# A change to a kernel

A Trainium2 kernel in Tile for eight cores. Each change is traced through the code before it is run; then its result is given, and at the end why.

## The inputs

From the reference program:

~~~python
kernel_name = 'mk_adj_resnorm_d1_adj_r2_447996'
_drawn_inputs = setup_float32
def setup_float32(seed: int=0):
    np.random.seed(seed)
    _w = jnp.asarray
    def _rec_inputs():
        import jax
        import jax.numpy as jnp
        _gk = jax.random.key(0)
        x = -0.0001538 + 1 * jax.random.normal(jax.random.fold_in(_gk, 1), (32, 256, 384), jnp.float32)
        _a = jax.random.bernoulli(jax.random.fold_in(_gk, 2), 0.03125, (32, 256, 256))
        _a = jnp.logical_or(_a, jnp.swapaxes(_a, -1, -2))
        _a = jnp.logical_or(_a, jnp.eye(256, dtype=bool))
        _af = _a.astype(jnp.float32)
        _af = _af * jax.random.uniform(jax.random.fold_in(_gk, 3), (32, 256, 256), jnp.float32, 0.05, 4.42607)
        adj = _af
        return (x, adj)
    x, adj = _rec_inputs()
    def _L0_gnn_setup():
        import jax, jax.numpy as jnp
        import numpy as np
        NUM_HEADS = 12
        HIDDEN = 384
        HEAD = HIDDEN // NUM_HEADS
        SCALE = HIDDEN ** (-0.5)
        key = jax.random.key(0)
        ks = jax.random.split(key, 8)
        B, N = (16, 256)
        std = HIDDEN ** (-0.5)
        return {'x': jax.random.normal(ks[0], (B, N, HIDDEN), dtype=jnp.float32), 'encoding_bias': jax.random.normal(ks[1], (B, N, N), dtype=jnp.float32), 'Wq': jax.random.normal(ks[2], (HIDDEN, HIDDEN), dtype=jnp.float32) * std, 'Wk': jax.random.normal(ks[3], (HIDDEN, HIDDEN), dtype=jnp.float32) * std, 'Wv': jax.random.normal(ks[4], (HIDDEN, HIDDEN), dtype=jnp.float32) * std, 'bv': jax.random.normal(ks[5], (HIDDEN,), dtype=jnp.float32) * 0.01, 'Wo': jax.random.normal(ks[6], (HIDDEN, HIDDEN), dtype=jnp.float32) * std, 'bo': jax.random.normal(ks[7], (HIDDEN,), dtype=jnp.float32) * 0.01}
    _L0_gnn_all = _L0_gnn_setup()
    _L0_gnn_in = {k: v for k, v in _L0_gnn_all.items() if k in ('Wq', 'Wk', 'Wv', 'bv', 'Wo', 'bo')}
    del _L0_gnn_all
    return {'x': x, 'adj': adj, 'L0_gnn_Wq': _L0_gnn_in['Wq'], 'L0_gnn_Wk': _L0_gnn_in['Wk'], 'L0_gnn_Wv': _L0_gnn_in['Wv'], 'L0_gnn_bv': _L0_gnn_in['bv'], 'L0_gnn_Wo': _L0_gnn_in['Wo'], 'L0_gnn_bo': _L0_gnn_in['bo']}
def setup_float32(seed=0):
    import zlib
    import numpy as np
    out = dict(_drawn_inputs(seed))
    spreads = {}
    factors = {'L0_gnn_bv': 5.199, 'L0_gnn_bo': 5.737}
    for name, (base, spread) in spreads.items():
        noise = np.random.default_rng([zlib.crc32(name.encode()), seed]).standard_normal(out[name].shape)
        drawn = base * np.exp(spread * noise) if base else spread * noise
        out[name] = jnp.asarray(drawn.astype(out[name].dtype))
    for name, factor in factors.items():
        out[name] = (out[name] * factor).astype(out[name].dtype)
    return out
def setup_inputs():
    return {k: jnp.asarray(v).astype(jnp.bfloat16) for k, v in setup_float32(0).items()}
~~~

## The kernel

This version passes the check below.

~~~python
import concourse.bass as bass
from concourse import mybir
from concourse.libnrt import (
    PhysicalAddress,
    get_dma_mask_from_physical,
    logical_to_physical_core_id,
)
from concourse.masks import make_identity
BF16 = mybir.dt.bfloat16
F32 = mybir.dt.float32
ALU = mybir.AluOpType
AF = mybir.ActivationFunctionType
ENG = mybir.EngineType
N_CORES = 8
B, N, H = 32, 256, 384
WARM = 5
HEADS, HD = 12, 32
VW = HD + 2
E_HI, R_LO, R_HI = 1e13, 1e-30, 1e15
BPC = B // N_CORES
SCALE = H ** -0.5
EPS = 1e-5
def input_shard_spec():
    return {}
def bcast(ap, shape):
    return ap.broadcast_to(shape)
def kernel(tc, ins, outs):
    nc = tc.nc
    x, adj, out = ins["x"], ins["adj"], outs[0]
    w_in = {k: ins["L0_gnn_W" + k] for k in "qkvo"}
    with (
        tc.sbuf_pool(name="const", bufs=1) as const,
        tc.sbuf_pool(name="work", bufs=3) as work,
        tc.sbuf_pool(name="small", bufs=4) as small,
        tc.psum_pool(name="ps_s", bufs=1) as ps_s,
        tc.psum_pool(name="ps_o", bufs=1) as ps_o,
        tc.psum_pool(name="ps_m", bufs=3) as ps_m,
    ):
        ident = const.tile([128, 128], BF16, name="ident")
        make_identity(nc, ident[:])
        zero = const.tile([128, 512], BF16, name="zero")
        nc.vector.memset(zero[:], 0.0)
        mhalf = const.tile([128, 2], F32, name="mhalf")
        nc.gpsimd.memset(mhalf[:], -0.5)
        xa = const.tile([128, BPC, 2, H], BF16, name="xa")
        xs = [xa[:, b] for b in range(BPC)]
        xb = [const.tile([128, 2, H], BF16, name=f"xb{b}") for b in range(BPC)]
        adja = const.tile([128, BPC, 2, N], BF16, name="adja")
        adjs = [adja[:, b] for b in range(BPC)]
        recs = const.tile([128, BPC * 3, 8, 2], F32, name="recs")
        esum = const.tile([128, 2 * BPC], F32, name="esum")
        ajunk = const.tile([128, 2 * N], BF16, name="ajunk")
        okall = const.tile([128, N_CORES], F32, name="okall")
        okme = okall[:, 0:1]
        ones = const.tile([128, 1], F32, name="ones")
        nc.gpsimd.memset(okall[:], 1.0)
        nc.gpsimd.memset(ones[:], 1.0)
        wa = {k: const.tile([128, 3, H], BF16, name=f"w{k}") for k in "qkvo"}
        bvb = const.tile([128, H], BF16, name="bvb")
        bob = const.tile([128, H], BF16, name="bob")
        def load_w(eng, k, lo, hi):
            eng.dma_start(
                out=wa[k][:, lo:hi], in_=w_in[k][lo * 128 : hi * 128, :].rearrange("(o p) i -> p o i", p=128)
            )
        def load_x(eng, rank, lo, hi):
            eng.dma_start(
                out=xa[:, lo:hi],
                in_=x[rank * BPC + lo : rank * BPC + hi].rearrange("b (p t) h -> p b (t h)", t=2),
            )
        def load_adj(eng, rank, lo, hi):
            eng.dma_start(
                out=adja[:, lo:hi],
                in_=adj[rank * BPC + lo : rank * BPC + hi].rearrange("b (p t) m -> p b (t m)", t=2),
            )
        nc.gpsimd.dma_start(out=bvb[:], in_=ins["L0_gnn_bv"][:].unsqueeze(0).broadcast_to([128, H]))
        nc.gpsimd.dma_start(out=bob[:], in_=ins["L0_gnn_bo"][:].unsqueeze(0).broadcast_to([128, H]))
        for arm in tc.SwitchCoreId([ENG.SP, ENG.Activation], n=128):
            rank = arm.logical % 8
            load_x(nc.sync, rank, 0, 1)
            load_w(nc.scalar, "q", 0, 1)
            load_w(nc.sync, "k", 0, 1)
            load_adj(nc.scalar, rank, 0, 1)
            load_w(nc.sync, "q", 1, 3)
            load_w(nc.sync, "k", 1, 3)
            load_w(nc.sync, "v", 0, 3)
            load_x(nc.sync, rank, 1, 2)
            load_adj(nc.sync, rank, 1, 2)
            load_w(nc.sync, "o", 0, 3)
            load_x(nc.sync, rank, 2, BPC)
            load_adj(nc.sync, rank, 2, BPC)
        v1 = [const.tile([128, 2, HEADS, VW], BF16, name=f"v1{b}") for b in range(BPC)]
        for b in range(BPC):
            nc.gpsimd.memset(v1[b][:, 0, :, HD:VW], 1.0)
            nc.gpsimd.memset(v1[b][:, 1, :, HD : HD + 1], 1.0)
            nc.gpsimd.memset(v1[b][:, 1, :, HD + 1 : VW], 0.0)
        xT = [const.tile([128, 3, N], BF16, name=f"xT{b}") for b in range(BPC)]
        wT = const.tile([128, 4, 3, H], BF16, name="wT")
        E = [const.tile([128, 2 * N], BF16, name=f"E{b}") for b in range(BPC)]
        qk = {(b, g): const.tile([128, 2, N], BF16, name=f"qk{b}{g}") for b in range(BPC) for g in range(3)}
        rounds = [(b, [t]) for b in range(BPC) for t in range(2)]
        every = [const.tile([128, N_CORES, len(ts) * H], BF16, name=f"every{r}") for r, (b, ts) in enumerate(rounds)]
        wslot = {k: i for i, k in enumerate("qkvo")}
        def transpose_w(parts):
            pt = ps_m.tile([128, len(parts), 3, 128], BF16, name="pm")
            for i, (k, o) in enumerate(parts):
                for ic in range(3):
                    nc.tensor.transpose(pt[:, i, ic, :], wa[k][:, o, ic * 128 : (ic + 1) * 128], ident[:])
            def evacuate(copies):
                for i, (k, o) in enumerate(parts):
                    copies[i % len(copies)](out=wT[:, wslot[k], :, o * 128 : (o + 1) * 128], in_=pt[:, i])
            return evacuate
        def transpose_x(b):
            pt = ps_m.tile([128, 3, N], BF16, name="pm")
            for ic in range(3):
                for t in range(2):
                    nc.tensor.transpose(
                        pt[:, ic, t * 128 : (t + 1) * 128], xs[b][:, t, ic * 128 : (ic + 1) * 128], ident[:]
                    )
            return lambda copy: copy(out=xT[b][:], in_=pt[:])
        def adj_exp(b):
            pt = ps_m.tile([128, 2, 2, 128], BF16, name="pm")
            for s in range(2):
                for t in range(2):
                    nc.tensor.transpose(
                        pt[:, s, t, :],
                        adjs[b][:, t, :].rearrange("p (m s) -> p s m", s=2)[:, s, :],
                        ident[:],
                    )
            return lambda: nc.scalar.activation(
                out=E[b][:],
                in_=pt[:].rearrange("p a b c -> p (a b c)"),
                func=AF.Exp,
                accum_out=esum[:, b : b + 1],
            )
        def project_qk(b, g):
            pq = ps_m.tile([128, 2, N], F32, name="pm")
            for i in range(2):
                for ic in range(3):
                    nc.tensor.matmul(
                        pq[:, i, :],
                        lhsT=wT[:, i, ic, g * 128 : (g + 1) * 128],
                        rhs=xT[b][:, ic, :],
                        start=ic == 0,
                        stop=ic == 2,
                    )
            return lambda copy: copy(out=qk[b, g][:], in_=pq[:])
        def project_v(b, s):
            pv = ps_m.tile([128, H], F32, name="pm")
            for ic in range(3):
                nc.tensor.matmul(
                    pv[:],
                    lhsT=xT[b][:, ic, s * 128 : (s + 1) * 128],
                    rhs=wT[:, 2, ic, :],
                    start=ic == 0,
                    stop=ic == 2,
                )
            return lambda: nc.vector.tensor_tensor(
                out=v1[b][:, s, :, 0:HD],
                in0=pv[:].rearrange("p (h d) -> p h d", d=HD),
                in1=bvb[:].rearrange("p (h d) -> p h d", d=HD),
                op=ALU.add,
            )
        def scores(b, g):
            ss = [ps_s.tile([128, 2, 2, N], F32, name=f"s_ps{hp}") for hp in range(2)]
            for s in range(2):
                for j in range(4):
                    r = slice(32 * j, 32 * j + 32)
                    nc.tensor.matmul(
                        ss[j // 2][:, j % 2, s, :],
                        lhsT=qk[b, g][r, 1, s * 128 : (s + 1) * 128],
                        rhs=qk[b, g][r, 0, :],
                        start=True,
                        stop=True,
                        tile_position=(32 * j, 0),
                    )
            return ss
        def new_pair(name):
            return [work.tile([128, 2, 2, N], BF16, name=name, bufs=6) for _ in range(2)]
        def exponent(ss, p_sb, hp, n):
            nc.scalar.activation(
                out=p_sb[hp][:].rearrange("p a b c -> p (a b) c")[:, :, n],
                in_=ss[hp][:].rearrange("p a b c -> p (a b) c")[:, :, n],
                func=AF.Exp,
                scale=SCALE,
            )
        def weigh(b, p_sb, p_w, hp, n, eng=None):
            weights = E[b][:].rearrange("p (b c) -> p b c", b=2)[:, :, n].unsqueeze(1)
            (eng or nc.vector).tensor_tensor(
                out=p_w[hp][:, :, :, n],
                in0=p_sb[hp][:, :, :, n],
                in1=weights.broadcast_to([128, 2, 2, n.stop - n.start]),
                op=ALU.mult,
            )
        def attend(b, g, pws, ts, bank=None):
            if bank is None:
                bank = ps_o.tile([128, 512], F32, name="po")[:]
            po = bank[:, 0 : 8 * VW].rearrange("p (a b) -> p a b", b=VW)
            for j in range(4):
                for t in ts:
                    for s in range(2):
                        nc.tensor.matmul(
                            po[:, t * 4 + j, :],
                            lhsT=pws[j // 2][:, j % 2, s, t * 128 : (t + 1) * 128],
                            rhs=v1[b][:, s, g * 4 + j, :],
                            start=s == 0,
                            stop=s == 1,
                        )
            on = work.tile([128, 8, HD], BF16, name="on", bufs=3)
            r = slice(4 * ts[0], 4 * ts[-1] + 4)
            rec = recs[:, b * 3 + g, r]
            nc.vector.reciprocal(out=rec, in_=po[:, r, HD:VW])
            def normalize():
                nc.vector.tensor_tensor(
                    out=on[:, r],
                    in0=po[:, r, 0:HD],
                    in1=rec[:, :, 0:1].broadcast_to([128, 4 * len(ts), HD]),
                    op=ALU.mult,
                )
            return bank, on, normalize
        def transpose_o(b, g, bank, on, ts):
            pt = bank[:, 384:512].bitcast(BF16).rearrange("p (t n) -> p t n", t=2)
            for t in ts:
                nc.tensor.transpose(pt[:, t, :], on[:, 4 * t : 4 * t + 4, :].rearrange("p h d -> p (h d)"), ident[:])
            tt = slice(ts[0], ts[-1] + 1)
            return lambda copy: copy(out=oTs[b][:, tt, g, :], in_=pt[:, tt])
        def project_out(b, t, py, parts):
            for c in parts:
                if c < 0:
                    nc.tensor.matmul(py[:], lhsT=ident[:], rhs=xb[b][:, t, :], start=True, stop=False)
                else:
                    nc.tensor.matmul(
                        py[:], lhsT=oTs[b][:, t, c, :], rhs=wT[:, 3, c, :], start=False, stop=c == 2
                    )
        def new_bank():
            return ps_m.tile([128, 512], F32, name="pm")[:]
        def new_out():
            return ps_m.tile([128, H], F32, name="pm")
        def statistics(py):
            st = small.tile([128, 6], F32, name="st")
            nc.vector.bn_stats(out=st[:], in_=py[:])
            return st
        def moments(st, shift=False):
            mv = small.tile([128, 2], F32, name="mv")
            nc.vector.bn_aggr(out=mv[:], in_=st[:])
            veps = small.tile([128, 1], F32, name="veps")
            rstd = small.tile([128, 1], F32, name="rstd")
            nc.gpsimd.tensor_scalar(veps[:], mv[:, 1:2], EPS, None, ALU.add)
            nc.gpsimd.tensor_tensor(out=rstd[:], in0=veps[:], in1=mhalf[:, 0:1], op=ALU.pow)
            if not shift:
                return mv, rstd
            nmr = small.tile([128, 1], F32, name="nmr")
            nc.gpsimd.tensor_scalar(nmr[:], mv[:, 0:1], rstd[:], -1.0, ALU.mult, ALU.mult)
            return mv, rstd, nmr
        def copy_out(py):
            ysb = work.tile([128, H], F32, name="ysb", bufs=4)
            nc.scalar.copy(out=ysb[:], in_=py[:])
            return ysb
        def layer_norm(st, ysb, res, t):
            mv, rstd = moments(st)
            nc.gpsimd.tensor_scalar(res[:, t, :], ysb[:], mv[:, 0:1], rstd[:], ALU.subtract, ALU.mult)
        for b in range(BPC):
            nc.gpsimd.tensor_tensor(
                out=xb[b][:], in0=xs[b][:], in1=bob[:].unsqueeze(1).broadcast_to([128, 2, H]), op=ALU.add
            )
        ress = [const.tile([128, 2, H], BF16, name=f"res{b}") for b in range(BPC)]
        oTs = [const.tile([128, 2, 3, 128], BF16, name=f"oT{b}") for b in range(BPC)]
        def exchange(cc, sem):
            b, ts = rounds[sem]
            cols = slice(ts[0] * H, (ts[-1] + 1) * H)
            tt = slice(ts[0], ts[-1] + 1)
            nc.sync.dma_start(out=out[b].rearrange("(p t) h -> p t h", t=2)[:, tt, :], in_=ress[b][:, tt, :])
            for arm in tc.SwitchCoreId([ENG.Pool, ENG.SP], n=128):
                rank = arm.logical % 8
                dst = logical_to_physical_core_id(arm.logical - rank, arm.node_id_4, trn_type="TRN2")
                if rank:
                    pa = PhysicalAddress.from_phys(dst)
                    cc.remote_dma(
                        every[sem][:, rank, :],
                        ress[b][:].rearrange("p t h -> p (t h)")[:, cols],
                        remote_sem=cc.sems[sem],
                        pid=pa.pnc,
                        routing_id=pa.rid,
                        dma_engine_mask=get_dma_mask_from_physical(arm.pa.phys, dst),
                    )
                else:
                    cc.wait_entry_barrier(synchronizes=[every[sem][:]])
                    inc = 0
                    for r in range(1, 8):
                        peer = logical_to_physical_core_id(arm.logical + r, arm.node_id_4, trn_type="TRN2")
                        inc += bin(get_dma_mask_from_physical(peer, dst)).count("1")
                    cc.wait_inc(cc.sems[sem], inc, acquire=[every[sem][:]])
                    nc.sync.dma_start(
                        out=out[:, :, :].rearrange("(r b) (p t) h -> p r b (t h)", b=BPC, t=2)[:, 1:, b, cols],
                        in_=every[sem][:, 1:, :],
                    )
        def check_adj(b):
            nc.scalar.activation(
                out=ajunk[:],
                in_=adjs[b].rearrange("p t m -> p (t m)"),
                func=AF.Exp,
                scale=-1.0,
                accum_out=esum[:, BPC + b : BPC + b + 1],
            )
        def check_rows():
            r, rh = (recs[:, :, :, i] for i in range(2))
            shape = [128, BPC * 3, 8]
            ge, ok, half, pad = (small.tile(shape, F32, name=n, bufs=1) for n in ("ge", "ok", "half", "pad"))
            okr = small.tile([128, 1], F32, name="okr", bufs=1)
            etop = small.tile([128, 1], F32, name="etop", bufs=1)
            nc.vector.tensor_scalar(ge[:], r, R_LO, None, ALU.is_ge)
            nc.vector.tensor_scalar(half[:], rh, 1.0 / 128, None, ALU.is_equal)
            nc.vector.scalar_tensor_tensor(ok[:], r, R_HI, ge[:], ALU.is_le, ALU.mult)
            nc.vector.scalar_tensor_tensor(pad[:], r, 1.0 / 256, half[:], ALU.is_equal, ALU.mult)
            nc.vector.tensor_reduce(out=etop[:], in_=esum[:], axis=mybir.AxisListType.X, op=ALU.max)
            nc.vector.tensor_tensor(out=ok[:], in0=ok[:], in1=pad[:], op=ALU.subtract)
            nc.vector.tensor_reduce(out=okr[:], in_=ok[:], axis=mybir.AxisListType.XY, op=ALU.min)
            nc.vector.scalar_tensor_tensor(okme, etop[:], E_HI, okr[:], ALU.is_le, ALU.mult)
        def exchange_ok(cc):
            for arm in tc.SwitchCoreId([ENG.Pool], n=128):
                rank = arm.logical % 8
                dst = logical_to_physical_core_id(arm.logical - rank, arm.node_id_4, trn_type="TRN2")
                if rank:
                    pa = PhysicalAddress.from_phys(dst)
                    cc.remote_dma(
                        okall[:, rank : rank + 1],
                        okme,
                        remote_sem=cc.sems[len(rounds)],
                        pid=pa.pnc,
                        routing_id=pa.rid,
                        dma_engine_mask=get_dma_mask_from_physical(arm.pa.phys, dst),
                    )
                else:
                    inc = 0
                    for r in range(1, 8):
                        peer = logical_to_physical_core_id(arm.logical + r, arm.node_id_4, trn_type="TRN2")
                        inc += bin(get_dma_mask_from_physical(peer, dst)).count("1")
                    cc.wait_inc(cc.sems[len(rounds)], inc, acquire=[okall[:]])
        def recompute(i):
            xi = work.tile([128, 2, H], BF16, name="f_x", bufs=1)
            ai = work.tile([128, 2, N], BF16, name="f_a", bufs=1)
            nc.sync.dma_start(out=xi[:], in_=x[bass.ds(i, 1)].rearrange("o (p t) h -> p (o t) h", t=2))
            nc.sync.dma_start(out=ai[:], in_=adj[bass.ds(i, 1)].rearrange("o (p t) m -> p (o t) m", t=2))
            xbi = work.tile([128, 2, H], BF16, name="f_xb", bufs=1)
            nc.gpsimd.tensor_tensor(
                out=xbi[:], in0=xi[:], in1=bob[:].unsqueeze(1).broadcast_to([128, 2, H]), op=ALU.add
            )
            xTi = work.tile([128, 3, N], BF16, name="f_xT", bufs=1)
            pt = ps_m.tile([128, 3, N], BF16, name="pm")
            for ic in range(3):
                for t in range(2):
                    nc.tensor.transpose(
                        pt[:, ic, t * 128 : (t + 1) * 128], xi[:, t, ic * 128 : (ic + 1) * 128], ident[:]
                    )
            nc.vector.tensor_copy(out=xTi[:], in_=pt[:])
            qki = work.tile([128, 3, 2, N], BF16, name="f_qk", bufs=1)
            for g in range(3):
                pq = ps_m.tile([128, 2, N], F32, name="pm")
                for w in range(2):
                    for ic in range(3):
                        nc.tensor.matmul(
                            pq[:, w, :],
                            lhsT=wT[:, w, ic, g * 128 : (g + 1) * 128],
                            rhs=xTi[:, ic, :],
                            start=ic == 0,
                            stop=ic == 2,
                        )
                nc.scalar.copy(out=qki[:, g], in_=pq[:])
            vi = work.tile([128, 2, H], BF16, name="f_v", bufs=1)
            for s in range(2):
                pv = ps_m.tile([128, H], F32, name="pm")
                for ic in range(3):
                    nc.tensor.matmul(
                        pv[:],
                        lhsT=xTi[:, ic, s * 128 : (s + 1) * 128],
                        rhs=wT[:, 2, ic, :],
                        start=ic == 0,
                        stop=ic == 2,
                    )
                nc.vector.tensor_tensor(out=vi[:, s], in0=pv[:], in1=bvb[:], op=ALU.add)
            resi = work.tile([128, 2, H], BF16, name="f_res", bufs=1)
            for t in range(2):
                on = work.tile([128, H], BF16, name="f_on", bufs=1)
                for g in range(3):
                    sp = [ps_s.tile([128, 2, 2, N], F32, name=f"s_ps{hp}") for hp in range(2)]
                    for j in range(4):
                        nc.tensor.matmul(
                            sp[j // 2][:, j % 2, 0, :],
                            lhsT=qki[32 * j : 32 * j + 32, g, 0, t * 128 : (t + 1) * 128],
                            rhs=qki[32 * j : 32 * j + 32, g, 1, :],
                            start=True,
                            stop=True,
                            tile_position=(32 * j, 0),
                        )
                    a = work.tile([128, 4, N], F32, name="f_s", bufs=1)
                    mx, big, den, keep = (
                        small.tile([128, 4, 1], F32, name=n, bufs=1) for n in ("f_mx", "f_big", "f_den", "f_keep")
                    )
                    for hp in range(2):
                        for m in range(2):
                            nc.vector.scalar_tensor_tensor(
                                a[:, 2 * hp : 2 * hp + 2].rearrange("p j (m s) -> p j m s", s=2)[:, :, :, m],
                                sp[hp][:, :, 0, m * 128 : (m + 1) * 128],
                                SCALE,
                                ai[:, t, :]
                                .rearrange("p (m s) -> p s m", s=2)[:, m : m + 1, :]
                                .broadcast_to([128, 2, 128]),
                                ALU.mult,
                                ALU.add,
                            )
                    nc.vector.tensor_reduce(out=mx[:], in_=a[:], axis=mybir.AxisListType.X, op=ALU.max)
                    nc.vector.tensor_reduce(
                        out=big[:], in_=a[:], axis=mybir.AxisListType.X, op=ALU.max, apply_absolute_value=True
                    )
                    nc.vector.tensor_tensor(
                        out=a[:], in0=a[:], in1=mx[:].broadcast_to([128, 4, N]), op=ALU.subtract
                    )
                    nc.scalar.activation(out=a[:], in_=a[:], func=AF.Exp)
                    nc.vector.tensor_reduce(out=den[:], in_=a[:], axis=mybir.AxisListType.X, op=ALU.add)
                    nc.vector.tensor_scalar(keep[:], big[:], 0.0, None, ALU.not_equal)
                    nc.vector.reciprocal(out=den[:], in_=den[:])
                    nc.vector.tensor_tensor(out=den[:], in0=den[:], in1=keep[:], op=ALU.mult)
                    pn = work.tile([128, 4, N], BF16, name="f_p", bufs=1)
                    nc.vector.tensor_tensor(
                        out=pn[:], in0=a[:], in1=den[:].broadcast_to([128, 4, N]), op=ALU.mult
                    )
                    pp = ps_m.tile([128, 4, 2, 128], BF16, name="pm")
                    pT = work.tile([128, 4, 2, 128], BF16, name="f_pT", bufs=1)
                    for j in range(4):
                        for s in range(2):
                            nc.tensor.transpose(
                                pp[:, j, s, :], pn[:, j, :].rearrange("p (m s) -> p s m", s=2)[:, s, :], ident[:]
                            )
                    nc.vector.tensor_copy(out=pT[:], in_=pp[:])
                    oo = ps_o.tile([128, 512], F32, name="po")
                    for j in range(4):
                        h = 4 * g + j
                        for s in range(2):
                            nc.tensor.matmul(
                                oo[:, j * HD : (j + 1) * HD],
                                lhsT=pT[:, j, s, :],
                                rhs=vi[:, s, h * HD : (h + 1) * HD],
                                start=s == 0,
                                stop=s == 1,
                            )
                    nc.vector.tensor_copy(
                        out=on[:, g * 128 : (g + 1) * 128].rearrange("p (j d) -> p j d", d=HD), in_=oo[:, 0:128].rearrange("p (j d) -> p j d", d=HD)
                    )
                po = ps_m.tile([128, 3, 128], BF16, name="pm")
                oT = work.tile([128, 3, 128], BF16, name="f_oT", bufs=1)
                for c in range(3):
                    nc.tensor.transpose(po[:, c, :], on[:, c * 128 : (c + 1) * 128], ident[:])
                nc.vector.tensor_copy(out=oT[:], in_=po[:])
                py = ps_m.tile([128, H], F32, name="pm")
                nc.tensor.matmul(py[:], lhsT=ident[:], rhs=xbi[:, t, :], start=True, stop=False)
                for c in range(3):
                    nc.tensor.matmul(py[:], lhsT=oT[:, c, :], rhs=wT[:, 3, c, :], start=False, stop=c == 2)
                ysb = copy_out(py)
                layer_norm(statistics(ysb), ysb, resi, t)
            nc.sync.dma_start(out=out[bass.ds(i, 1)].rearrange("o (p t) h -> p (o t) h", t=2), in_=resi[:])
        steps = [(b, g) for b in range(BPC) for g in range(3)]
        acopy, vcopy = nc.scalar.copy, nc.vector.tensor_copy
        copies = {"a": acopy, "v": vcopy}
        full, halves = slice(0, N), [slice(0, 128), slice(128, N)]
        plan = (
            "X0 Wq0 Wk0 x0 wq0:a wk0:v Q0 q0:a J0 j0 Wq1k1 wq1k1:v S0 E0 Q1 q1:v Wq2k2 wq2k2:v Wv0v1 Wv2"
            " M0.0 wv0v1:v wv2:a M0.1"
            " S1 E1 Q2 q2:a K0 X1 V0.0 V0.1 x1 v0.0 v0.1 M1.0 M1.1"
            " S2 E2 Q3 q3:a A0 n0 J1 j1 K1 V1.0 O0 M2.0 o0 M2.1 v1.0 Q4 q4:a"
            " S3 E3 A1 n1 V1.1 M3.0 X2 O1 o1 v1.1 M3.1 x2 Q5 q5:a"
            " S4 E4 A2 B3 n2 n3 Q6 q6:a Wo0o1 M4.0 O2 O3 o2 o3 M4.1 wo0o1:av"
            " S5 E5 K2 Wo2 J2 A4 wo2:v n4 Y0.0 y0.0 j2 M5.0 V2.0 O4 o4 M5.1 s0.0 Q7 q7:a"
            " S6 E6 A5 g0.0 n5 Z0 v2.0 V2.1 Y0.1 y0.1 K3 M6.0 O5 o5 v2.1 M6.1 s0.1 Q8 q8:a"
            " S7 E7 A6 g0.1 n6 Z1 X3 Y1.0 y1.0 x3:v M7.0 J3 O6 o6 M7.1 j3 s1.0 Q9 q9:a"
            " S8 E8 A7 g1.0 n7 Z2 Y1.1 y1.1 M8.0 V3.0 O7 o7 M8.1 s1.1 Q10 q10:a"
            " S9 E9 A8 g1.1 n8 Z3 v3.0 V3.1 Q11 M9.0 q11:a O8 o8 v3.1 M9.1"
            " S10 E10 Y2.0 s2.0 A9 t2.0 n9 M10.0 S11 F0 O9 M10.1 o9 F1 Y2.1 s2.1 a2.0 Z4 N0 A10 t2.1 n10 G0.0 B0 m0 N1"
            " G0.1 O10 o10:a U0 u0:a a2.1 Z5 G1.0 B1 m1 C0 G1.1 h0 U1 u1:a i0 C1 h1 i1 D"
        )
        def run(cc, plan):
            ss, psb, pws, on, ev, py = {}, {}, {}, {}, {}, {}
            for token in plan.split():
                op, arg = token[0], token[1:]
                key, _, how = arg.partition(":")
                if op == "S":
                    ss[int(arg)] = scores(*steps[int(arg)])
                elif op == "E":
                    i = int(arg)
                    psb[i], pws[i] = new_pair("p_sb"), new_pair("p_w")
                    for hp in range(2):
                        exponent(ss[i], psb[i], hp, full)
                elif op == "M":
                    i, hp = (int(v) for v in arg.split("."))
                    weigh(steps[i][0], psb[i], pws[i], hp, full)
                elif op == "F":
                    i = len(steps) - 1
                    if arg == "0":
                        psb[i], pws[i] = new_pair("p_sb"), new_pair("p_w")
                    for hp in range(2):
                        exponent(ss[i], psb[i], hp, halves[int(arg)])
                elif op == "N":
                    i = len(steps) - 1
                    for hp in range(2):
                        eng = nc.gpsimd if (arg, hp) == ("1", 0) else nc.vector
                        weigh(steps[i][0], psb[i], pws[i], hp, halves[int(arg)], eng)
                elif op == "A":
                    i = int(arg)
                    *on[i], ev["n" + arg] = attend(*steps[i], pws[i], [0, 1])
                elif op == "O":
                    i = int(arg)
                    ev["o" + arg] = transpose_o(*steps[i], *on[i], [0, 1])
                elif op in "oux":
                    ev[op + key](copies[how or "v"])
                elif op == "W":
                    ev["w" + arg] = transpose_w([(arg[k], int(arg[k + 1])) for k in range(0, len(arg), 2)])
                elif op == "w":
                    ev[op + key]([copies[c] for c in how])
                elif op == "Q":
                    ev["q" + arg] = project_qk(*steps[int(arg)])
                elif op == "q":
                    ev[op + key](copies[how])
                elif op == "X":
                    ev["x" + arg] = transpose_x(int(arg))
                elif op == "J":
                    ev["j" + arg] = adj_exp(int(arg))
                elif op == "V":
                    ev["v" + arg] = project_v(*(int(v) for v in arg.split(".")))
                elif op == "Y":
                    b, t = (int(v) for v in arg.split("."))
                    py[arg] = new_out()
                    project_out(b, t, py[arg], (-1, 0, 1, 2))
                elif op == "y":
                    b, t = (int(v) for v in arg.split("."))
                    py[arg] = copy_out(py[arg])
                elif op == "s":
                    ev["s" + arg] = statistics(py[arg])
                elif op == "g":
                    b, t = (int(v) for v in arg.split("."))
                    layer_norm(ev["s" + arg], py[arg], ress[b], t)
                elif op == "Z":
                    exchange(cc, int(arg))
                elif op == "G":
                    b = BPC - 1
                    c, t = (int(v) for v in arg.split("."))
                    if c == 0:
                        py[t] = new_out()[:] if t == 0 else ps_s.tile(
                            [128, 2, 2, N], F32, name="s_ps1"
                        )[:, 0].rearrange("p a b -> p (a b)")[:, 0:H]
                    project_out(b, t, py[t], (1,) if c else (-1, 0))
                elif token == "B3":
                    *on[3], ev["n3"] = attend(*steps[3], pws[3], [0, 1], new_bank())
                elif op == "B":
                    i, t = len(steps) - 1, int(arg)
                    if t == 0:
                        banks = ps_s.tile([128, 2, 2, N], F32, name="s_ps0")
                        bank = banks[:, 0].rearrange("p a b -> p (a b)")
                    else:
                        bank = None
                    *on[t - 2], ev["m" + arg] = attend(*steps[i], pws[i], [t], bank)
                elif op == "U":
                    t = int(arg)
                    ev["u" + arg] = transpose_o(*steps[-1], *on[t - 2], [t])
                elif op == "C":
                    project_out(BPC - 1, int(arg), py[int(arg)], (2,))
                elif op == "K":
                    check_adj(int(arg))
                elif op == "t":
                    ev["t" + arg] = moments(ev["s" + arg], shift=True)
                elif op == "a":
                    b, t = (int(v) for v in arg.split("."))
                    rstd, shift = ev["t" + arg][1:]
                    nc.scalar.activation(
                        out=ress[b][:, t, :], in_=py[arg][:], func=AF.Identity, scale=rstd[:], bias=shift[:]
                    )
                elif op == "h":
                    ev["h" + arg] = statistics(py[int(arg)])
                elif op == "i":
                    ev["i" + arg] = moments(ev["h" + arg])
                elif op == "D":
                    b = BPC - 1
                    for t in range(2):
                        mv, rstd = ev[f"i{t}"]
                        nc.vector.tensor_scalar(
                            ress[b][:, t, :], py[t][:], mv[:, 0:1], rstd[:], ALU.subtract, ALU.mult
                        )
                        exchange(cc, len(rounds) - 2 + t)
                else:
                    ev[token]()
        with (
            tc.collective(
                replica_groups=[list(range(8))], shared_outs=[e[:] for e in every] + [okall[:]], sems=len(rounds) + 1
            ) as cc,
            tc.manual_schedule(engines={ENG.PE, ENG.DVE, ENG.Activation, ENG.SP}),
        ):
            warm = ps_s.tile([128, 2, 2, N], F32, name="s_ps1")
            for _ in range(WARM):
                nc.tensor.matmul(warm[:, 0], lhsT=zero[:, 0:128], rhs=zero[:], start=True, stop=True)
            run(cc, plan)
            check_rows()
            exchange_ok(cc)
        bad = small.tile([128, N_CORES], F32, name="bad", bufs=1)
        badp = small.tile([128, 1], F32, name="badp", bufs=1)
        badi = small.tile([1, 1], mybir.dt.int32, name="badi", bufs=1)
        nc.vector.tensor_scalar(bad[:], okall[:], 1.0, 0.0, ALU.not_equal, ALU.add, accum_out=badp[:])
        pb = ps_m.tile([1, 1], F32, name="pm")
        nc.tensor.matmul(pb[:], lhsT=badp[:], rhs=ones[:], start=True, stop=True)
        nc.vector.tensor_copy(out=badi[:], in_=pb[:])
        count = nc.values_load(badi[:], min_val=0, max_val=128 * N_CORES)
        with tc.If(count > 0):
            with tc.For_i(0, B) as i:
                recompute(i)
~~~

## The check

Each version is built for the chip and then run in the instruction-level simulator with its race detector on. The run must end, and the outputs must be finite and agree with the reference within bounds. A version can fail by a data race, a semaphore race, a deadlock, NaN or inf, wrong values, a read of memory that it has not written, or a refusal by the build. The simulator fills memory that was never written with NaN and refuses most reads of bytes that still belong to an earlier tile. Tile gives a tile its slot at its first write; tiles of one tag take their slots in the order in which the code first writes them, while other ready work may be reordered; a deadlock over slots is found when the kernel is built.

## Change 1, to the kernel above

~~~diff
--- before.py
+++ after.py
@@ -473,8 +473,8 @@
             " S7 E7 A6 g0.1 n6 Z1 X3 Y1.0 y1.0 x3:v M7.0 J3 O6 o6 M7.1 j3 s1.0 Q9 q9:a"
             " S8 E8 A7 g1.0 n7 Z2 Y1.1 y1.1 M8.0 V3.0 O7 o7 M8.1 s1.1 Q10 q10:a"
             " S9 E9 A8 g1.1 n8 Z3 v3.0 V3.1 Q11 M9.0 q11:a O8 o8 v3.1 M9.1"
-            " S10 E10 Y2.0 s2.0 A9 t2.0 n9 M10.0 S11 F0 O9 M10.1 o9 F1 Y2.1 s2.1 a2.0 Z4 N0 A10 t2.1 n10 G0.0 B0 m0 N1"
-            " G0.1 O10 o10:a U0 u0:a a2.1 Z5 G1.0 B1 m1 C0 G1.1 h0 U1 u1:a i0 C1 h1 i1 D"
+            " S10 E10 Y2.0 s2.0 A9 t2.0 n9 M10.0 S11 F0 O9 M10.1 o9 F1 Y2.1 s2.1 a2.0 Z4 N0 N1 A10 t2.1 n10 G0.0 B0 m0"
+            " B1 m1 G0.1 O10 o10:a U0 u0:a a2.1 Z5 U1 u1:a G1.0 C0 G1.1 C1 h0 i0 h1 i1 D"
         )
         def run(cc, plan):
             ss, psb, pws, on, ev, py = {}, {}, {}, {}, {}, {}
@@ -552,9 +552,7 @@
                     i, t = len(steps) - 1, int(arg)
                     if t == 0:
                         banks = ps_s.tile([128, 2, 2, N], F32, name="s_ps0")
-                        bank = banks[:, 0].rearrange("p a b -> p (a b)")
-                    else:
-                        bank = None
+                    bank = banks[:, t].rearrange("p a b -> p (a b)")
                     *on[t - 2], ev["m" + arg] = attend(*steps[i], pws[i], [t], bank)
                 elif op == "U":
                     t = int(arg)
@@ -574,14 +572,19 @@
                 elif op == "h":
                     ev["h" + arg] = statistics(py[int(arg)])
                 elif op == "i":
-                    ev["i" + arg] = moments(ev["h" + arg])
+                    ev["i" + arg] = moments(ev["h" + arg], shift=arg == "0")
                 elif op == "D":
                     b = BPC - 1
                     for t in range(2):
-                        mv, rstd = ev[f"i{t}"]
-                        nc.vector.tensor_scalar(
-                            ress[b][:, t, :], py[t][:], mv[:, 0:1], rstd[:], ALU.subtract, ALU.mult
-                        )
+                        mv, rstd, *nmr = ev[f"i{t}"]
+                        if nmr:
+                            nc.scalar.activation(
+                                out=ress[b][:, t, :], in_=py[t][:], func=AF.Identity, scale=rstd[:], bias=nmr[0][:]
+                            )
+                        else:
+                            nc.vector.tensor_scalar(
+                                ress[b][:, t, :], py[t][:], mv[:, 0:1], rstd[:], ALU.subtract, ALU.mult
+                            )
                         exchange(cc, len(rounds) - 2 + t)
                 else:
                     ev[token]()
~~~

### Trace

1. The diff, hunk by hunk.
 - Hunk 1, the plan tail: `N1` moves from after `m0` to right after `N0`. `B1 m1` moves from after `G1.0` to before `G0.1`. `U1 u1:a` now precedes `G1.0`. The end becomes `C0 G1.1 C1 h0 i0 h1 i1 D`. This touches tags `s_ps0`, `s_ps1`, `po`, `pm`, `on`, `p_w`, `st`, `mv`, `rstd`.
 - Hunk 2, op `B`: `bank = banks[:, t]` for both t, so `B1` leaves tag `po` and uses the second half of the `s_ps0` tile.
 - Hunk 3, op `i`: `shift=arg == "0"` adds an `nmr` tile for i0.
 - Hunk 4, op `D`: t=0 is normalised by a ScalarE Identity activation; t=1 keeps the vector op.

2. Plan, DVE order. From `Z4` on, DVE runs N0 hp0, N0 hp1, N1 hp1, the reciprocal of A10, bn_aggr of t2.1, n10, the reciprocal of B0, m0, the reciprocal of B1, m1, then h0, i0, h1, i1 and the t=1 normalise. N1 reads `psb[11]` columns 128:256, written by `F1`, which precedes `a2.0` on ACT. F1 needs only S11. A10 on PE needs M10.0 and M10.1, both issued earlier on DVE. It also needs the `po` slot from step 9, whose last reader `o9` (how empty, so the vector copy) comes before N0. No wait points forward.

3. Does the Pool half of N1 close a cycle? With `(arg, hp) == ("1", 0)`, `eng` is `nc.gpsimd`; it writes `p_w[0][:, :, :, 128:256]` from SBUF operands, which Pool may touch. B1 reads exactly that half through `t * 128 : (t + 1) * 128` with t=1, and B0 reads 0:128, written by N0. Pool's earlier work is the t2.0 moments and Z4. Z4's rank-0 wait needs the peers' round 4, and the peers send that after their own a2.0, with no dependence on rank 0's B1. N1 was already emitted after Z4, so B1 waiting on Pool adds no loop between cores.

4. Slots of `on`, bufs=3. Each slot is taken in `normalize`, the first write: n9, n10, m0, m1. When m1 writes, n10 and m0 are both live, because O10 and U0 now come later. The third slot belonged to n9, and its reader O9 stands before A10 on PE. So m1 waits on an already issued PE instruction. Three live tiles fit three slots; a fourth never appears, since no `attend` follows in this plan.

5. PSUM for `B`. The tile is `[128, 2, 2, N]` F32: 2·2·256·4 = 4096 bytes, two banks. `banks[:, 0]` is 2·256·4 = 2048 bytes, one bank, and `banks[:, 1]` is the next. Is `banks` set when t=1? `B0` precedes `B1` in the plan and the name is local to `run`, so it is. The slot of `s_ps0` was last used by S11 and read by F0 and F1 on ACT; B0's first matmul waits for F1, which waits only for S11. No cycle.

6. Trips of `attend` in B1: j=0..3, t=1, s=0,1. The outputs are `po[:, 4 + j, :]`, columns 136 to 271 of bank 1, each group opened with `start=s == 0` and closed at s=1 before the next opens. The PSUM page of the Trainium skill says such an opening matmul clears the bits of the whole 2 KiB bank. Within bank 1 only finished groups lose their bits; bank 0 is untouched, and no group there is open. The reciprocal reads `po[:, r, HD:VW]` with r = 4:8, written columns only.

7. Can PE writing bank 1 collide with DVE reading bank 0 during m0? These are different banks, so the hardware rule for one bank × quadrant does not bite. U0 writes inside `bank[:, 384:512]` of bank 0; its input `on` comes from m0, the last DVE reader of that bank. U1 stands to m1 the same way in bank 1. ACT's u0 reads bank 0 while U1 writes bank 1: disjoint again. u0 and u1 read `pt[:, tt]` only, which the matching transpose wrote. The two bf16 transpose blocks start at column 384, an aligned place with 128 elements each, so the pairs fill whole words.

8. Output accumulators. G0.0 opens `py[0]` in a `pm` slot. Live `pm` tiles then: Y2.0 until a2.0, Y2.1 until a2.1, G0.0; three slots for three tiles. G0.1 takes `s_ps1`, freed by F1; its first write follows S11's in code order. Between G0.1 and C1 the open groups share no bank with B, U or O10 (`s_ps0`, `po`). So the clears by transposes do not reach `py[0]` or `py[1]`.
 Inputs: G0.t reads `oTs[3][:, t, 0]` from o9; G1.t reads index 1 from `o10:a`, before `G1.0`; C0 and C1 read index 2 from `u0:a` and `u1:a`, both earlier. Each chain runs -1, 0, 1, 2 with `stop` on 2.

9. ACT order: a2.0, o10, u0, a2.1, u1, D's t=0. a2.1 needs t2.1: bn_aggr on DVE before n10, then Pool. It does not depend on u1 or later. U1 on PE needs m1 only. O10 on PE follows G0.1 and needs n10, which is before m0. All edges go backward in the plan.

10. The new `i` and `D`. With arg "0", `moments` returns (mv, rstd, nmr), so `*nmr` is a one-element list; with "1" it is empty and the vector branch runs. `nmr` is -mean·rstd, written by `nc.gpsimd.tensor_scalar` from SBUF, and the activation gives rstd·y − mean·rstd, equal to (y − mean)·rstd up to float32 rounding. Per-partition scale and bias operands and a PSUM input are what the ScalarE page allows; the output is bf16 in SBUF, so the PSUM write-dtype rule does not apply. `small` has bufs=4: `rstd` live at the end is i0, i1 and released older ones, so nothing stalls.

11. Is D's read of `py[0]` a bank conflict? ACT reads the `pm` bank; h0's DVE read of it comes earlier and feeds i0, which feeds `rstd` and `nmr`, so ACT waits for it. DVE reads `py[1]` in `s_ps1`. `exchange(cc, 6)` reads `ress[3][:, 0]` after ACT's write, a tracked tile dependence; round 7 reads `[:, 1]`. Semaphore indices 6 and 7 and their increments are untouched.

12. `check_rows` reads `recs`; both B reciprocals still write row 11, 0:4 and 4:8. `recompute` takes `po` and `s_ps0` afterwards, with their last readers issued earlier.

13. Weighing: nothing was found on slots, banks, bits or operands. The riskiest new access is B1's matmul into `banks[:, 1]`, closed by the tile shape `[128, 2, 2, N]` in F32, which puts t=1 in a bank of its own. The second is m1 holding the third `on` slot, closed by O9 preceding A10. The forecast is that the version will pass.

Verdict before the run: it passes the check (chance of passing: 91 in 100).

### Result

The version passed the check.

## Why change 1 passed

A near version deadlocked:

~~~text
concourse.bass_interp.DeadlockException: Deadlock detected!
Tile po_3389 (needed by I-3390, InstMatmult from kernel.py::201) is waiting for a slot of tag 'po' (without tag= or offset=, a tile's tag is its name) of pool 'ps_o' (bufs=1); all of that tag's slots are held by po_3346.
If the tiles on a line above must be live at the same time, raise bufs= for their tag or give some of them another tag.
Core 0, ins I-3391, InstMatmult from kernel.py::201 deadlocked waiting for instruction I-3390, InstMatmult from kernel.py::201 to start in instruction I-3391
[cut]
~~~

From that version to this one:

~~~diff
--- before.py
+++ after.py
@@ -553,7 +553,5 @@
                     if t == 0:
                         banks = ps_s.tile([128, 2, 2, N], F32, name="s_ps0")
-                        bank = banks[:, 0].rearrange("p a b -> p (a b)")
-                    else:
-                        bank = None
+                    bank = banks[:, t].rearrange("p a b -> p (a b)")
                     *on[t - 2], ev["m" + arg] = attend(*steps[i], pws[i], [t], bank)
                 elif op == "U":
~~~

The most fragile place is where `B1` gets its PSUM. The new plan tail puts `B1 m1` before `G0.1 O10 o10:a`. `A10` takes the only slot of tag `po` (`ps_o` has `bufs=1`), and that tile stays in use until `O10` writes its transposes into it and `o10:a` copies them out. PE is in `tc.manual_schedule`, so `B1` precedes `O10` there.

In the near version `bank = None` for t=1, so `attend` makes a new `po` tile. Its first matmul waits for a slot that only `O10` and `o10:a`, issued behind it, can free. The message says so: `po_3389`, needed by I-3390, waits for a slot of tag `po` "held by po_3346", which is the tile of `A10`: no other tile of that tag comes between `A10` and `B1` in the code. I-3391 waits behind I-3390.

`bank = banks[:, t]` needs no new slot. `B1` writes the second 2 KiB bank of the `s_ps0` tile that `B0` already took, whose earlier holder is read last by `F1`, before both. In the passing kernel `bank = None` was safe because `O10 o10:a` preceded `B1`.

The deciding rule, that a tile waits while another tile holds its tag's only slot, comes from the message; that `O10` and `o10:a` still have to access the holder comes from the code.

On a chip. No chip run of this version is shown, and a pass in the simulator leaves that open.

The trace in hindsight. The forecast was right. Steps 5 and 6 decided it: `B1` stays in the `s_ps0` tile, two banks of 2048 bytes, columns 136 to 271. Step 1 notes that "`B1` leaves tag `po`", but no step says that `A10` holds `po` until `o10:a`, which is what makes the hunk necessary.

Step 3 is false where it counts "Z4's rank-0 wait" as work that stands on Pool before N1: `cc.wait_inc` executes nothing there, and later accesses to `every[4]` wait. Its conclusion stands.

Step 7 is also wrong that both transpose blocks start at column 384. `U1` writes `pt[:, 1]`, which starts at float32 column 448 of its bank; that place is aligned too, so the conclusion stands.

The result settles the slot questions of steps 4, 5 and 8.

To carry over. When a manual plan moves a PSUM writer ahead of an older tile's transpose and copy, check whether it takes a new slot of that tile's tag; with `bufs=1`, no accessor of the older tile, on any engine, may depend on an instruction that stands behind the new tile's first write on the writer's engine.
